# A change to a kernel

A Trainium2 kernel in Tile for eight cores. Each change is traced through the code before it is run; then its result is given, and at the end why.

## The inputs

From the reference program:

~~~python
kernel_name = 'mk_macaron_d2_jaxref_r8_a8c8f8'
~~~

The reference program's inputs, by name, type and shape, before any split over the cores:

~~~text
L0_attn_x: bfloat16 [1, 2048, 128]
L0_attn_Wq: bfloat16 [128, 128]
L0_attn_Wk: bfloat16 [128, 128]
L0_attn_Wv: bfloat16 [128, 128]
L0_attn_Wo: bfloat16 [128, 128]
L0_ffn_Wr: bfloat16 [8, 128]
L0_ffn_We: bfloat16 [8, 128, 128]
L1_attn_Wq: bfloat16 [128, 128]
L1_attn_bq: bfloat16 [128]
L1_attn_Wk: bfloat16 [128, 128]
L1_attn_bk: bfloat16 [128]
L1_attn_Wv: bfloat16 [128, 128]
L1_attn_bv: bfloat16 [128]
L1_attn_Wo: bfloat16 [128, 128]
L1_attn_bo: bfloat16 [128]
L1_ffn_Wr: bfloat16 [128, 8]
L1_ffn_br: bfloat16 [8]
L1_ffn_W1: bfloat16 [8, 128, 512]
L1_ffn_b1: bfloat16 [8, 512]
L1_ffn_W2: bfloat16 [8, 512, 128]
L1_ffn_b2: bfloat16 [8, 128]
~~~

## The kernel

This version passes the check below.

~~~python
import concourse.bass as bass
from concourse import mybir
F32 = mybir.dt.float32
BF = mybir.dt.bfloat16
U32 = mybir.dt.uint32
ALU = mybir.AluOpType
AF = mybir.ActivationFunctionType
AX = mybir.AxisListType
GROUPS = [list(range(8))]
E_PE, E_ACT, E_DVE = mybir.EngineType.PE, mybir.EngineType.Activation, mybir.EngineType.DVE
SHARD = ("core_a", "core_b", "hbm")
def input_shard_spec():
    return {"L0_attn_x": (None, SHARD, None)}
def kernel(tc, ins, outs):
    nc = tc.nc
    PE, DVE, ACT, POOL, SP = nc.tensor, nc.vector, nc.scalar, nc.gpsimd, nc.sync
    out = outs[0]
    SYNC = mybir.DependencyInfo(mybir.DependencyClass.Sync, mybir.DependencyReason.DATA)
    ACT.preload_act_table_set("natural_log_exp_and_others")
    pid_pe = PE.partition_id()
    with tc.sbuf_pool(name="sb", bufs=1) as sb, tc.psum_pool(name="ps", bufs=1) as pp:
        BANK = 2048
        uid = [0]
        def T(shape, dt=F32, name=None):
            uid[0] += 1
            n = f"{name or 't'}_{uid[0]}"
            return sb.tile(shape, dt, name=n, tag=n)
        def P(shape, bank, dt=F32, name=None):
            uid[0] += 1
            n = f"{name or 'p'}_{uid[0]}"
            return pp.tile(shape, dt, name=n, tag=n, offset=bank * BANK)
        def table(name, after, before=()):
            i = ACT.preload_act_table_set(name)
            tc.add_manual_dep(i.ins, after.ins.name, SYNC, reason="table order")
            return i
        def load(shape, src, name, eng=SP, dt=BF):
            t = T(shape, dt, name)
            i = eng.dma_start(out=t[:], in_=src)
            return t, i
        xin, _ = load([128, 2, 128], ins["L0_attn_x"].rearrange("o (p c) d -> p (o c) d", c=2), "xin")
        wr0, _ = load([8, 128], ins["L0_ffn_Wr"][:, :], "wr0")
        we, _ = load([128, 8, 128], ins["L0_ffn_We"].rearrange("e d f -> d e f"), "we")
        sq = {}
        for n in ["L0_attn_Wk", "L0_attn_Wv", "L0_attn_Wq", "L0_attn_Wo"]:
            sq[n], _ = load([128, 128], ins[n][:, :], n)
        late = []
        def load_late(shape, src, name):
            t, i = load(shape, src, name)
            late.append(i)
            return t
        for n in ["L1_attn_Wk", "L1_attn_Wv", "L1_attn_Wq", "L1_attn_Wo"]:
            sq[n] = load_late([128, 128], ins[n][:, :], n)
        wr1 = load_late([128, 8], ins["L1_ffn_Wr"][:, :], "wr1")
        w1 = load_late([128, 8, 512], ins["L1_ffn_W1"].rearrange("e d h -> d e h"), "w1")
        cols = T([128, 3], BF, "cols")
        for j, n in enumerate(["L1_attn_bq", "L1_attn_bk", "L1_attn_bv"]):
            late.append(SP.dma_start(out=cols[:, j : j + 1], in_=ins[n].rearrange("(p o) -> p o", o=1)))
        bo_row = load_late([1, 128], ins["L1_attn_bo"].rearrange("(o d) -> o d", o=1), "bo_row")
        br_row = load_late([1, 8], ins["L1_ffn_br"].rearrange("(o d) -> o d", o=1), "br_row")
        b1 = load_late([8, 512], ins["L1_ffn_b1"][:, :], "b1")
        b2 = load_late([8, 128], ins["L1_ffn_b2"][:, :], "b2")
        w2 = T([128, 8, 4, 128], BF, "w2")
        w2_dma = SP.dma_start(out=w2[:], in_=ins["L1_ffn_W2"].rearrange("e (p k) f -> p e k f", k=4))
        dz = T([128, 512], BF, "dz")
        DVE.memset(dz[:], 0.0)
        ident = T([128, 128], BF, "ident")
        DVE.memset(ident[:], 0.0)
        POOL.affine_select(out=ident[:], in_=ident[:], pattern=[[-1, 128]], compare_op=ALU.not_equal, fill=1.0, base=0, channel_multiplier=1)
        iota8 = T([128, 8], F32, "iota8")
        POOL.iota(iota8[:], pattern=[[1, 8]], base=0, channel_multiplier=0, allow_small_or_imprecise_dtypes=True)
        J = T([128, 8, 128], BF, "J")
        DVE.memset(J[:], -1.0)
        for ee in range(8):
            POOL.affine_select(out=J[:, ee], in_=J[:, ee], pattern=[[-1, 128]], compare_op=ALU.not_equal, fill=float(ee), base=0, channel_multiplier=1)
        ones = T([128, 128], BF, "ones")
        DVE.memset(ones[:], 1.0)
        upper = T([128, 128], BF, "upper")
        POOL.memset(upper[:], 0.0)
        POOL.affine_select(out=upper[:], in_=upper[:], pattern=[[-1, 128]], compare_op=ALU.is_ge, fill=1.0, base=0, channel_multiplier=1)
        before = T([8, 8, 128], BF, "before")
        POOL.memset(before[:], 0.0)
        POOL.affine_select(out=before[:], in_=before[:], pattern=[[-1, 8], [0, 128]], compare_op=ALU.is_ge, fill=1.0, base=0, channel_multiplier=1)
        eps5 = T([128, 1], F32, "eps5")
        POOL.memset(eps5[:], 1e-5)
        mhalf = T([128, 2], F32, "mhalf")
        POOL.memset(mhalf[:], -0.5)
        eps6 = T([128, 1], F32, "eps6")
        POOL.memset(eps6[:], 1e-6)
        hm = T([128, 16], F32, "hm")
        POOL.memset(hm[:], 1.0)
        POOL.affine_select(out=hm[:], in_=hm[:], pattern=[[-8, 16]], compare_op=ALU.is_ge, fill=0.0, base=0, channel_multiplier=1)
        POOL.affine_select(out=hm[:], in_=hm[:], pattern=[[8, 16]], compare_op=ALU.is_ge, fill=0.0, base=7, channel_multiplier=-1)
        v9 = T([128, 2, 16, 9], BF, "v9")
        hmb = T([128, 16], BF, "hmb")
        hm4 = T([128, 4], F32, "hm4")
        hv = hm[:].rearrange("p (g j) -> p g j", j=4)
        hs = T([128, 2, 4], F32, "hs")
        v9all = T([128, 8, 2, 16, 9], BF, "v9all")
        def more_constants(after):
            ops = [POOL.memset(v9[:], 1.0), POOL.tensor_copy(hmb[:], hm[:])]
            ops.append(POOL.tensor_tensor(out=hs[:], in0=hv[:, 0:2], in1=hv[:, 2:4], op=ALU.add))
            ops.append(POOL.tensor_tensor(out=hm4[:], in0=hs[:, 0], in1=hs[:, 1], op=ALU.add))
            for i in range(8):
                ops.append(POOL.memset(v9all[:, i], 1.0))
            for i in ops:
                tc.add_manual_dep(i.ins, after.ins.name, SYNC, reason="after the first exchange")
        x = T([128, 2, 128], F32, "x")
        pw = P([128, 8], 7, BF, "pw")
        PE.transpose(pw[:], wr0[:], ident[0:8, 0:8])
        wr0T = T([128, 8], BF, "wr0T")
        ACT.copy(wr0T[:], pw[:])
        def transposed(names, bank, after=None):
            pw = P([128, 4, 128], bank, BF, "pw")
            for j, n in enumerate(names):
                i = PE.transpose(pw[:, j, :], sq[n][:], ident[:])
                if after is not None:
                    tc.add_manual_dep(i.ins, after.ins.name, SYNC, reason="off the critical path")
            t = T([128, 4, 128], BF, "wT")
            ACT.copy(t[:], pw[:])
            return t
        def b3(ap, n):
            return ap.unsqueeze(2).to_broadcast([ap.shape[0], ap.shape[1], n])
        io28 = iota8[:].unsqueeze(1).to_broadcast([128, 2, 8])
        def warm(k, lhsT, bank):
            t = P([128, 512], bank, F32, "warm")
            for _ in range(k):
                PE.matmul(t[:], lhsT, dz[:], start=True, stop=True)
        class Norm:
            def __init__(self, xt, cs=(0, 1), bank=6):
                self.xt, self.cs, self.bank = xt, cs, bank
                self.a, self.b = cs[0], cs[-1] + 1
                st = T([128, 2, 6], F32, "st")
                self.mv = T([128, 2, 2], F32, "mv")
                for c in cs:
                    DVE.bn_stats(st[:, c, :], xt[:, c, :])
                for c in cs:
                    DVE.bn_aggr(self.mv[:, c, :], st[:, c, :])
            def centred(self):
                self.xc = T([128, 2, 128], BF, "xc")
                self.xcT = T([128, 2, 128], BF, "xcT")
                pt = P([128, 2, 128], self.bank, BF, "pt")
                for c in self.cs:
                    DVE.tensor_scalar(self.xc[:, c, :], self.xt[:, c, :], self.mv[:, c, 0:1], None, ALU.subtract)
                    PE.transpose(pt[:, c, :], self.xc[:, c, :], ident[:])
                DVE.tensor_copy(self.xcT[:, self.a : self.b], pt[:, self.a : self.b])
                return self
            def rstd(self):
                ln = T([128, 2], F32, "ln")
                self.rs = T([128, 2], F32, "rs")
                s = slice(self.a, self.b)
                ACT.activation(ln[:, s], self.mv[:, s, 1], AF.Ln, bias=eps5[:])
                self.rs_op = ACT.activation(self.rs[:, s], ln[:, s], AF.Exp, scale=-0.5)
                return self
            def rstd_pool(self):
                ve = T([128, 2], F32, "ve")
                self.rs = T([128, 2], F32, "rs")
                s = slice(self.a, self.b)
                DVE.tensor_single_scalar(ve[:, s], self.mv[:, s, 1], 1e-5, ALU.add)
                POOL.tensor_tensor(out=self.rs[:, s], in0=ve[:, s], in1=mhalf[:, s], op=ALU.pow)
                return self
            def scaled(self):
                self.xn = T([128, 2, 128], BF, "xn")
                for c in self.cs:
                    DVE.tensor_scalar(self.xn[:, c, :], self.xt[:, c, :], self.mv[:, c, 0:1], self.rs[:, c : c + 1], ALU.subtract, ALU.mult)
                return self
            def transposes(self, bank):
                self.pt2 = P([128, 2, 128], bank, BF, "pt")
                for c in self.cs:
                    PE.transpose(self.pt2[:, c, :], self.xn[:, c, :], ident[:])
                return self
            def scaledT(self, bank):
                self.transposes(bank)
                self.xnT = T([128, 2, 128], BF, "xnT")
                DVE.tensor_copy(self.xnT[:, self.a : self.b], self.pt2[:, self.a : self.b])
                return self
        def moe0(xt, w0, extra):
            n = Norm(xt)
            warm(w0, dz[:, 0:128], 5)
            n.rstd()
            n.centred()
            warm(1, n.xc[:, 0, :], 5)
            lg = P([128, 2, 8], 7, F32, "lg")
            for c in range(2):
                PE.matmul(lg[:, c, :], n.xcT[:, c, :], wr0T[:], start=True, stop=True)
            ys = T([128, 2, 8, 128], BF, "ys")
            def experts(c, hf):
                y = P([128, 4, 128], 2 * c + hf, F32, "y")
                PE.matmul(y[:], n.xcT[:, c, :], we[:, 4 * hf : 4 * hf + 4, :], start=True, stop=True)
                ACT.copy(ys[:, c, 4 * hf : 4 * hf + 4, :], y[:])
            experts(0, 0)
            experts(0, 1)
            m8 = T([128, 2, 8], F32, "m8")
            ix = T([128, 2, 8], U32, "ix")
            for c in range(2):
                DVE.max(m8[:, c, :], lg[:, c, :])
            for c in range(2):
                DVE.max_index(ix[:, c, :], m8[:, c, :], lg[:, c, :])
            eq = T([128, 2, 2, 8], BF, "eq")
            for k in range(2):
                DVE.tensor_tensor(out=eq[:, :, k, :], in0=io28, in1=b3(ix[:, :, k], 8), op=ALU.is_equal)
            pc = P([1, 8], 7, F32, "pc")
            for j in range(4):
                PE.matmul(pc[:], ones[:, 0:1], eq[:, j % 2, j // 2, :], start=j == 0, stop=j == 3)
            experts(1, 0)
            ixf = T([128, 2, 2], F32, "ixf")
            d = T([128, 2], F32, "d")
            DVE.tensor_tensor(out=d[:], in0=m8[:, :, 1], in1=m8[:, :, 0], op=ALU.subtract)
            DVE.tensor_copy(ixf[:], ix[:, :, 0:2])
            DVE.tensor_tensor(out=d[:], in0=d[:], in1=n.rs[:], op=ALU.mult)
            e = T([128, 2], F32, "e")
            ACT.activation(e[:], d[:], AF.Exp)
            D = T([128, 2, 2, 8, 128], BF, "D")
            DVE.tensor_scalar(D[:, 0, 0], J[:], ixf[:, 0, 0:1], None, ALU.is_equal)
            cnt = T([1, 8], BF, "cnt")
            DVE.tensor_copy(cnt[:], pc[:])
            allc = T([8, 8], BF, "allc")
            with tc.collective(replica_groups=GROUPS, shared_outs=[allc[:]], sems=1) as cc:
                inc = cc.remote_dma_broadcast_einops(allc[:], cnt[:], remote_sem=cc.sems[0], repeat="R p e -> S (R p) e")
                cc.wait_inc(cc.sems[0], inc, acquire=[allc[:]])
            s = T([128, 2], F32, "s")
            ga = T([128, 2, 2], F32, "ga")
            g = T([128, 4, 8], F32, "g")
            DVE.tensor_scalar(s[:], e[:], 2.0, 2.0, ALU.mult, ALU.add)
            DVE.tensor_scalar(D[:, 0, 1], J[:], ixf[:, 0, 1:2], None, ALU.is_equal)
            DVE.reciprocal(s[:], s[:])
            DVE.tensor_scalar(D[:, 1, 0], J[:], ixf[:, 1, 0:1], None, ALU.is_equal)
            DVE.tensor_tensor(out=ga[:, :, 0], in0=s[:], in1=n.rs[:], op=ALU.mult)
            DVE.tensor_scalar(D[:, 1, 1], J[:], ixf[:, 1, 1:2], None, ALU.is_equal)
            DVE.tensor_tensor(out=ga[:, :, 1], in0=ga[:, :, 0], in1=e[:], op=ALU.mult)
            DVE.tensor_tensor(out=g[:], in0=eq[:].rearrange("p c k e -> p (c k) e"), in1=b3(ga[:].rearrange("p c k -> p (c k)"), 8), op=ALU.mult)
            experts(1, 1)
            pos = P([128, 2, 8], 4, F32, "pos")
            for c in range(2):
                for j in range(4):
                    PE.matmul(pos[:, c, :], upper[:], eq[:, j // 2, j % 2, :], start=c + j == 0, stop=False, skip_group_check=True)
                if c == 1:
                    for k in range(2):
                        PE.matmul(pos[:, 1, :], ident[:], eq[:, 0, k, :], start=False, stop=False, skip_group_check=True)
            sel = [P([128, 2, 128], 6 + c, F32, "sel") for c in range(2)]
            def choose(c, k):
                for ee in range(8):
                    PE.matmul(sel[c][:, k, :], D[:, c, k, ee, :], ys[:, c, ee, :], start=ee + k == 0, stop=ee == 7, skip_group_check=True)
            choose(0, 0)
            choose(0, 1)
            choose(1, 0)
            for c in range(2):
                PE.matmul(pos[:, c, :], before[:, bass.ds(pid_pe, 1), :], allc[:], start=False, stop=True, skip_group_check=True)
            choose(1, 1)
            extra(n)
            gk = T([128, 2, 2, 8], F32, "gk")
            gv = g[:].rearrange("p (c k) e -> p c k e", k=2)
            for k in range(2):
                fin = DVE.scalar_tensor_tensor(out=gk[:, :, k], in0=pos[:], scalar=769.0, in1=gv[:, :, k], op0=ALU.is_lt, op1=ALU.mult)
            gs = T([128, 2, 2], F32, "gs")
            DVE.tensor_reduce(gs[:], gk[:], axis=AX.X, op=ALU.add)
            for k in range(2):
                for c in range(2):
                    DVE.scalar_tensor_tensor(out=x[:, c, :], in0=sel[c][:, k, :], scalar=gs[:, c, k : k + 1], in1=(xt if k == 0 else x)[:, c, :], op0=ALU.mult, op1=ALU.add)
            return fin
        def linattn(xt, w):
            n = Norm(xt)
            warm(3, dz[:, 0:128], 0)
            n.rstd().centred()
            warm(1, n.xc[:, 0, :], 0)
            pka = P([128, 2, 128], 5, F32, "pka")
            pkb = P([128, 2, 128], 4, F32, "pkb")
            pv = P([128, 2, 128], 3, F32, "pv")
            for c in range(2):
                PE.matmul(pka[:, c, :], n.xcT[:, c, :], w[:, 0, :], start=True, stop=True)
            for c in range(2):
                PE.matmul(pkb[:, c, :], n.xcT[:, c, :], w[:, 0, :], start=True, stop=True)
            for c in range(2):
                PE.matmul(pv[:, c, :], n.xcT[:, c, :], w[:, 1, :], start=True, stop=True)
            n.scaled().transposes(6)
            warm(3, n.xc[:, 0, :], 0)
            ek = T([128, 2, 128], F32, "ek")
            rk = T([128, 2, 128], F32, "rk")
            kf = T([128, 2, 128], BF, "kf")
            for c in range(2):
                ACT.activation(ek[:, c], pka[:, c], AF.Exp, scale=n.rs[:, c : c + 1])
                DVE.tensor_scalar(rk[:, c], pkb[:, c], n.rs[:, c : c + 1], 0.0, ALU.mult, ALU.max)
            for c in range(2):
                ACT.mul(v9[:, c, :, 0:8], pv[:, c].rearrange("p (h m) -> p h m", m=8), n.rs[:, c : c + 1])
            DVE.scalar_tensor_tensor(out=kf[:], in0=rk[:], scalar=1.0, in1=ek[:], op0=ALU.add, op1=ALU.min)
            pkk = P([128, 16, 9], 7, F32, "pkk")
            for c in range(2):
                PE.matmul(pkk[:], kf[:, c, :], v9[:, c, :, :], start=c == 0, stop=c == 1)
            n.xnT = T([128, 2, 128], BF, "xnT")
            DVE.tensor_copy(n.xnT[:], n.pt2[:])
            pqa = P([128, 256], 2, F32, "pqa")
            pqb = P([128, 256], 1, F32, "pqb")
            PE.matmul(pqa[:], w[:, 2, :], n.xnT[:], start=True, stop=True)
            PE.matmul(pqb[:], w[:, 2, :], n.xnT[:], start=True, stop=True)
            warm(4, n.xc[:, 0, :], 0)
            tm = T([128, 16, 9], F32, "tm")
            DVE.tensor_tensor(out=tm[:], in0=pkk[:], in1=b3(hm[:], 9), op=ALU.mult)
            kvc = T([128, 9], F32, "kvc")
            DVE.tensor_reduce(kvc[:], tm[:].rearrange("p h m -> p m h"), axis=AX.X, op=ALU.add)
            allk = T([128, 8, 9], F32, "allk")
            with tc.collective(replica_groups=GROUPS, shared_outs=[allk[:]], sems=1) as cc:
                inc = cc.remote_dma_broadcast_einops(allk[:], kvc[:], remote_sem=cc.sems[0], repeat="R p e -> S p R e")
                cc.wait_inc(cc.sems[0], inc, acquire=[allk[:]])
            eq = T([128, 256], F32, "eq")
            rq = T([128, 256], F32, "rq")
            qf = T([128, 256], BF, "qf")
            ACT.activation(eq[:], pqa[:], AF.Exp)
            DVE.tensor_single_scalar(rq[:], pqb[:], 0.0, ALU.max)
            DVE.scalar_tensor_tensor(out=qf[:], in0=rq[:], scalar=1.0, in1=eq[:], op0=ALU.add, op1=ALU.min)
            kvs = T([128, 9], F32, "kvs")
            got = DVE.tensor_reduce(kvs[:], allk[:].rearrange("p r m -> p m r"), axis=AX.X, op=ALU.add)
            ksb = T([128, 16, 8], BF, "ksb")
            DVE.tensor_scalar(ksb[:], b3(hm[:], 8), kvs[:, 8:9], None, ALU.mult)
            kvb = T([128, 16, 8], BF, "kvb")
            DVE.tensor_tensor(out=kvb[:], in0=b3(hm[:], 8), in1=kvs[:, 0:8].unsqueeze(1).to_broadcast([128, 16, 8]), op=ALU.mult)
            pd = P([128, 256], 5, F32, "pd")
            PE.matmul(pd[:], ksb[:], qf[:], start=True, stop=True)
            pn = P([128, 256], 4, F32, "pn")
            PE.matmul(pn[:], kvb[:], qf[:], start=True, stop=True)
            warm(3, ksb[:].rearrange("p h m -> p (h m)"), 0)
            den = T([128, 256], F32, "den")
            ACT.activation(den[:], pd[:], AF.Ln, bias=eps6[:])
            rden = T([128, 256], F32, "rden")
            at = T([128, 2, 128], BF, "at")
            po = [P([128, 128], 2 + c, F32, "po") for c in range(2)]
            for c in range(2):
                cs = slice(128 * c, 128 * c + 128)
                ACT.activation(rden[:, cs], den[:, cs], AF.Exp, scale=-1.0)
                DVE.tensor_tensor(out=at[:, c, :], in0=pn[:, cs], in1=rden[:, cs], op=ALU.mult)
                PE.matmul(po[c][:], at[:, c, :], w[:, 3, :], start=True, stop=True)
            for c in range(2):
                DVE.tensor_tensor(out=xt[:, c, :], in0=po[c][:], in1=xt[:, c, :], op=ALU.add)
            return got
        w1v = w1[:].rearrange("d e (p k) -> d e k p", k=4)
        b1v = b1[:].rearrange("e (p k) -> e k p", k=4)
        class Moe1:
            def __init__(self, xt, c):
                self.xt, self.c = xt, c
                self.D = T([128, 8, 128], BF, "D1")
                self.xm = T([128, 8, 128], BF, "xm")
                self.ys = T([128, 8, 128], BF, "ys1")
            def copy(self, eng, o, i):
                if eng == "A":
                    ACT.copy(o, i)
                else:
                    DVE.tensor_copy(o, i)
            def logits(self, n, bank):
                c = self.c
                self.n = n
                self.pl = P([128, 8], bank, F32, "pl")
                PE.matmul(self.pl[:], n.xcT[:, c, :], wr1[:], start=True, stop=True)
                self.lg = T([128, 8], F32, "lg1")
                DVE.scalar_tensor_tensor(out=self.lg[:], in0=self.pl[:], scalar=n.rs[:, c : c + 1], in1=brb[:], op0=ALU.mult, op1=ALU.add)
            def top1(self):
                self.m8 = T([128, 8], F32, "m8")
                DVE.max(self.m8[:], self.lg[:])
            def top1_index(self):
                self.ix = T([128, 8], U32, "ix")
                DVE.max_index(self.ix[:], self.m8[:], self.lg[:])
            def top1_float(self):
                self.ixf = T([128, 1], F32, "ixf")
                DVE.tensor_copy(self.ixf[:], self.ix[:, 0:1])
            def select(self, j):
                DVE.tensor_scalar(self.D[:, 4 * j : 4 * j + 4], J[:, 4 * j : 4 * j + 4], self.ixf[:], None, ALU.is_equal)
            def onehot(self):
                self.Mb = T([128, 8], BF, "Mb")
                DVE.tensor_scalar(self.Mb[:], iota8[:], self.ixf[:], None, ALU.is_equal)
            def onehotT(self, bank, eng):
                pmt = P([8, 128], bank, F32, "pmt")
                PE.matmul(pmt[:], self.Mb[:], ident[:], start=True, stop=True)
                self.MT = T([8, 128], BF, "MT")
                self.copy(eng, self.MT[:], pmt[:])
            def mask(self, j, bank, eng):
                pm = P([128, 4, 128], bank, F32, "pm")
                PE.matmul(pm[:], self.n.xn[:, self.c, :], self.D[:, 4 * j : 4 * j + 4, :], start=True, stop=True)
                self.copy(eng, self.xm[:, 4 * j : 4 * j + 4, :], pm[:])
            def up(self, bank, experts):
                if experts[0] == 0:
                    self.ph = P([128, 4, 128], bank, F32, "ph")
                for ee in experts:
                    for k in range(4):
                        PE.matmul(self.ph[:, k], w1v[:, ee, k, :], self.xm[:, ee], start=ee + k == 0, stop=False, skip_group_check=True)
            def up_bias(self):
                for k in range(4):
                    PE.matmul(self.ph[:, k], b1v[:, k, :], self.MT[:], start=False, stop=True, skip_group_check=True)
            def act(self):
                self.h = T([128, 4, 128], BF, "h")
                return ACT.activation(self.h[:], self.ph[:], AF.Gelu)
            def down(self, lo, hi, bank, eng):
                y = P([128, hi - lo, 128], bank, F32, "y1")
                for k in range(4):
                    PE.matmul(y[:], self.h[:, k, :], w2[:, lo:hi, k, :], start=k == 0, stop=k == 3)
                return lambda: self.copy(eng, self.ys[:, lo:hi, :], y[:])
            def combine(self, bank, o):
                pc = P([128, 128], bank, F32, "pcomb")
                PE.matmul(pc[:], self.MT[:], b2[:], start=True, stop=False)
                for ee in range(8):
                    PE.matmul(pc[:], self.D[:, ee, :], self.ys[:, ee, :], start=False, stop=ee == 7)
                DVE.scalar_tensor_tensor(out=o, in0=pc[:], scalar=0.5, in1=self.xt[:, self.c, :], op0=ALU.mult, op1=ALU.add)
        kT = None
        cst = {}
        def transposed(names, bank):
            pw = P([128, 4, 128], bank, BF, "pw")
            for j, n in enumerate(names):
                PE.transpose(pw[:, j, :], sq[n][:], ident[:])
            t = T([128, 4, 128], BF, "wT")
            ACT.copy(t[:], pw[:])
            return t
        def extra_a(n):
            cst["wA"] = transposed(["L0_attn_Wk", "L0_attn_Wv", "L0_attn_Wq", "L0_attn_Wo"], 5)
        def extra_b(n):
            cst["wB"] = transposed(["L1_attn_Wk", "L1_attn_Wv", "L1_attn_Wq", "L1_attn_Wo"], 5)
        with tc.manual_schedule(engines={E_PE, E_ACT, E_DVE}):
            fin = moe0(xin, 6, extra_a)
            more_constants(fin)
            for i in late:
                tc.add_manual_dep(i.ins, fin.ins.name, SYNC, reason="after the first exchange")
            got = linattn(x, cst["wA"])
            tc.add_manual_dep(w2_dma.ins, got.ins.name, SYNC, reason="after the second exchange")
            moe0(x, 3, extra_b)
        wB = cst["wB"]
        pb = P([128, 2, 128], 5, F32, "pb")
        PE.matmul(pb[0:1, 0, :], cols[:, 2:3], wB[:, 3, :], start=True, stop=True)
        PE.matmul(pb[:, 1, 0:8], ones[0:1, :], br_row[:], start=True, stop=True)
        brow = T([1, 128], BF, "brow")
        bvo = T([1, 128], F32, "bvo")
        colf = T([128, 2], F32, "colf")
        brb = T([128, 8], F32, "brb")
        bqm = T([128, 4], F32, "bqm")
        def small_constants():
            DVE.tensor_tensor(out=brow[:], in0=bvo[:], in1=bo_row[:], op=ALU.add)
            DVE.tensor_copy(colf[:], cols[:, 0:2])
            DVE.tensor_scalar(bqm[:], hm4[:], colf[:, 0:1], None, ALU.mult)
        kT = T([128, 8, 2, 128], BF, "kT")
        qb = T([128, 2, 128], BF, "qb")
        qm = T([128, 2, 4, 128], BF, "qm")
        xall = [None, None]
        an = [T([128, 16, 8], BF, "an") for _ in range(2)]
        kmx = T([16, 2, 4], F32, "kmx")
        qmx = T([16, 2], F32, "qmx")
        xo = T([128, 2, 128], BF, "xo")
        def keys(c, slots, src):
            pk = P([128, 2, 2, 128], 7, F32, "pk")
            m = len(slots)
            for j, i in enumerate(slots):
                PE.matmul(pk[:, 0, j, :], wB[:, 0, :], src(i), start=True, stop=True)
            for j, i in enumerate(slots):
                PE.matmul(pk[:, 1, j, :], src(i), wB[:, 1, :], start=True, stop=True)
            i = slots[0]
            DVE.tensor_scalar(kT[:, i : i + m, c, :], pk[:, 0, 0:m], colf[:, 1:2], None, ALU.add)
            return lambda: DVE.tensor_copy(v9all[:, i : i + m, c, :, 0:8], pk[:, 1, 0:m].rearrange("p i (h m) -> p i h m", m=8))
        def more_keys(c, slots):
            keys(c, slots, lambda i: xall[c][:, bass.ds((pid_pe + i) % 8, 1), :])()
        def send(n, c):
            xa = T([128, 8, 128], BF, "xall")
            with tc.collective(replica_groups=GROUPS, shared_outs=[xa[:]], sems=1) as cc:
                inc = cc.remote_dma_broadcast_einops(xa[:], n.xnT[:, c, :], remote_sem=cc.sems[0], repeat="R p e -> S p R e")
                cc.wait_inc(cc.sems[0], inc, acquire=[xa[:]])
            xall[c] = xa
        def queries(n, c, bank, bank2):
            pq = P([128, 128], bank, F32, "pq1")
            PE.matmul(pq[:], wB[:, 2, :], n.xnT[:, c, :], start=True, stop=True)
            if bank2 is not None:
                pa = P([128, 128], bank2, F32, "pq2")
                PE.matmul(pa[:], wB[:, 2, :], n.xnT[:, c, :], start=True, stop=True)
                for j in (2, 3):
                    ACT.activation(qm[:, c, j, :], pa[:], AF.Identity, bias=bqm[:, j : j + 1], scale=hm4[:, j : j + 1])
            DVE.tensor_scalar(qb[:, c], pq[:], colf[:, 0:1], None, ALU.add)
            for j in range(2 if bank2 is not None else 4):
                DVE.tensor_scalar(qm[:, c, j, :], qb[:, c], hm4[:, j : j + 1], None, ALU.mult)
        entries = [(hf, c, i, hq) for hf in range(2) for c in range(2) for i in range(8) for hq in range(4)]
        units = [(entries[0:3], 0), (entries[3:4], 3)]
        nbank = 0
        for lo, hi in ((4, 64), (64, 128)):
            for j in range(lo, hi, 3):
                units.append((entries[j : min(j + 3, hi)], nbank))
                nbank = 3 - nbank
        lastA = [u for u, (es_, _) in enumerate(units) if es_[0][0] == 0][-1]
        po = [P([128, 16, 9], 6, F32, "po"), None]
        ess = {}
        started = [False, False]
        def scores(u):
            ent, b0 = units[u]
            m = len(ent)
            pS = P([128, m, 4, 128], b0, F32, "pS")
            for j, (hf, c, i, hq) in enumerate(ent):
                r = slice(32 * hq, 32 * hq + 32)
                PE.matmul(pS[:, j], kT[r, i, c, :], qm[r, hf, :, :], start=True, stop=True)
            es = sb.tile([128, 3, 4, 128], BF, name=f"es_{u}", tag="es", bufs=4)
            ess[u] = es
            return ACT.activation(es[:, 0:m], pS[:], AF.Exp, scale=8.0 ** -0.5)
        def av(u):
            es = ess.pop(u)
            for j, (hf, c, i, hq) in enumerate(units[u][0]):
                for h4 in range(4):
                    hh = 4 * hq + h4
                    PE.matmul(po[hf][:, hh, :], es[:, j, h4, :], v9all[:, i, c, hh, :],
                              start=not started[hf], stop=(i == 7 and c == 1), skip_group_check=True)
                    started[hf] = True
        def squares(src, n):
            t = T([128, n], BF, "sq")
            DVE.tensor_tensor(out=t[:], in0=src, in1=src, op=ALU.mult)
            return t
        def sums(t, n, dst):
            ps = P([16, n], 7, F32, "psq")
            PE.matmul(ps[:], hmb[:], t[:], start=True, stop=True)
            DVE.tensor_reduce(dst, ps[:], axis=AX.X, op=ALU.max)
        def divide(hf, p):
            rd = T([128, 16], F32, "rd")
            DVE.reciprocal(rd[:], p[:, :, 8])
            DVE.tensor_tensor(out=an[hf][:], in0=p[:, :, 0:8], in1=b3(rd[:], 8), op=ALU.mult)
        ef = T([128, 16, 128], BF, "ef")
        eT = T([128, 16, 128], BF, "eT")
        mx = T([128, 1], F32, "mx")
        mx4 = T([128, 4], F32, "mx4")
        qh = T([128, 128], BF, "qh")
        acc = T([128, 16, 9], F32, "acc")
        def true_max(hf):
            ks = kT[:].rearrange("p i c t -> p (i c t)")
            with tc.For_i(0, 16) as j:
                hh = bass.ds(j, 1)
                DVE.tensor_scalar(qh[:], qb[:, hf], hm[:, hh], None, ALU.mult)
                for b in range(4):
                    pS = P([128, 512], 6, F32, "pF")
                    PE.matmul(pS[:], qh[:], ks[:, 512 * b : 512 * b + 512], start=True, stop=True)
                    DVE.tensor_reduce(mx4[:, b : b + 1], pS[:], axis=AX.X, op=ALU.max)
                DVE.tensor_reduce(mx[:], mx4[:], axis=AX.X, op=ALU.max)
                DVE.tensor_single_scalar(mx[:], mx[:], -(8.0 ** -0.5), ALU.mult)
                for b in range(4):
                    pS = P([128, 512], 6, F32, "pF")
                    PE.matmul(pS[:], qh[:], ks[:, 512 * b : 512 * b + 512], start=True, stop=True)
                    ACT.activation(ef[:, 4 * b : 4 * b + 4].rearrange("p c k -> p (c k)"), pS[:], AF.Exp, bias=mx[:], scale=8.0 ** -0.5)
                    pT = P([128, 4, 128], 7, BF, "pT")
                    for ch in range(4):
                        PE.transpose(pT[:, ch, :], ef[:, 4 * b + ch, :], ident[:])
                    DVE.tensor_copy(eT[:, 4 * b : 4 * b + 4], pT[:])
                pf = P([128, 9], 6, F32, "pf")
                for ch in range(16):
                    PE.matmul(pf[:], eT[:, ch, :], v9all[:, ch // 2, ch % 2, hh, :], start=ch == 0, stop=ch == 15)
                DVE.tensor_copy(acc[:, hh, :], pf[:])
            divide(hf, acc)
        flag = []
        def check():
            pr = T([16, 3], F32, "pr")
            DVE.tensor_reduce(pr[:, 0:1], kmx[:].rearrange("p c j -> p (c j)"), axis=AX.X, op=ALU.max)
            DVE.tensor_reduce(pr[:, 1:2], qmx[:], axis=AX.X, op=ALU.max)
            DVE.tensor_tensor(out=pr[:, 2:3], in0=pr[:, 0:1], in1=pr[:, 1:2], op=ALU.mult)
            ok = T([16, 1], BF, "ok")
            DVE.tensor_single_scalar(ok[:], pr[:, 2:3], 8.0 * 75.0 * 75.0, ALU.is_le)
            return ok
        def check2(ok):
            pf = P([1, 1], 7, F32, "pflag")
            PE.matmul(pf[:], ok[:], ones[0:16, 0:1], start=True, stop=True)
            fl = T([1, 1], mybir.dt.int32, "fl")
            DVE.tensor_copy(fl[:], pf[:])
            return fl
        def guard(hf):
            with tc.If(flag[0] < 16):
                true_max(hf)
        def project_out(hf, banks):
            pt = P([128, 128], banks[0], BF, "pt")
            PE.transpose(pt[:], an[hf][:].rearrange("p h m -> p (h m)"), ident[:])
            aT = T([128, 128], BF, "aT")
            DVE.tensor_copy(aT[:], pt[:])
            return aT
        def project_out2(hf, banks, aT):
            px = P([128, 128], banks[1], F32, "px")
            PE.matmul(px[:], ones[0:1, 0:128], brow[:], start=True, stop=False)
            PE.matmul(px[:], aT[:], wB[:, 3, :], start=False, stop=True)
            DVE.tensor_tensor(out=x[:, hf, :], in0=px[:], in1=x[:, hf, :], op=ALU.add)
        with tc.manual_schedule(engines={E_PE, E_ACT, E_DVE}):
            A, B = Moe1(x, 0), Moe1(x, 1)
            ACT.copy(brb[:], pb[:, 1, 0:8])
            ACT.copy(bvo[:], pb[0:1, 0, :])
            n = Norm(x)
            warm(5, dz[:, 0:128], 4)
            n.rstd().centred()
            n.xn = T([128, 2, 128], BF, "xn")
            def xn(c):
                DVE.tensor_scalar(n.xn[:, c, :], x[:, c, :], n.mv[:, c, 0:1], n.rs[:, c : c + 1], ALU.subtract, ALU.mult)
            warm(1, n.xc[:, 0, :], 4)
            xn(0)
            A.logits(n, 6)
            B.logits(n, 7)
            warm(6, n.xc[:, 0, :], 4)
            A.top1()
            B.top1()
            A.top1_index()
            B.top1_index()
            A.top1_float()
            B.top1_float()
            A.select(0)
            A.mask(0, 0, "A")
            A.select(1)
            A.mask(1, 1, "A")
            A.onehot()
            xn(1)
            B.select(0)
            B.select(1)
            B.onehot()
            warm(2, n.xc[:, 0, :], 4)
            A.up(5, (0, 1, 2, 3))
            A.onehotT(6, "A")
            B.mask(0, 2, "D")
            B.mask(1, 3, "A")
            B.onehotT(7, "D")
            A.up(5, (4, 5, 6, 7))
            A.up_bias()
            A.act()
            B.up(4, (0, 1, 2, 3))
            small_constants()
            A.down(0, 4, 0, "D")()
            A.down(4, 8, 1, "A")()
            B.up(4, (4, 5, 6, 7))
            B.up_bias()
            A.combine(6, x[:, 0, :])
            g = B.act()
            table("natural_log_exp_and_others", g)
            B.down(0, 4, 2, "A")()
            nA = Norm(x, (0,)).rstd_pool()
            B.down(4, 8, 3, "A")()
            nA.scaled().scaledT(6)
            send(nA, 0)
            vA = keys(0, [0], lambda i: nA.xnT[:, 0, :])
            queries(nA, 0, 6, 1)
            B.combine(5, x[:, 1, :])
            vA()
            steps = {}
            def at_step(u, f):
                steps.setdefault(u, []).append(f)
            st = {}
            def b_norm():
                st["n"] = Norm(x, (1,)).rstd_pool()
            def b_send():
                st["n"].scaled().scaledT(7)
                send(st["n"], 1)
            def b_own():
                queries(st["n"], 1, 7, None)
                keys(1, [0], lambda i: st["n"].xnT[:, 1, :])()
            at_step(0, b_norm)
            at_step(1, lambda: more_keys(0, [1, 2]))
            at_step(2, b_send)
            at_step(3, lambda: more_keys(0, [3, 4]))
            at_step(4, lambda: more_keys(0, [5, 6]))
            at_step(6, b_own)
            at_step(8, lambda: more_keys(0, [7]))
            at_step(9, lambda: more_keys(1, [1, 2]))
            at_step(11, lambda: more_keys(1, [3, 4]))
            at_step(13, lambda: more_keys(1, [5, 6]))
            at_step(14, lambda: more_keys(1, [7]))
            jobs = [(kT[:, 2 * j : 2 * j + 2, c, :], 256, kmx[:, c, j : j + 1]) for c in range(2) for j in range(4)]
            jobs += [(qb[:, c], 128, qmx[:, c : c + 1]) for c in range(2)]
            sq_t = {}
            for m, (src, w, dst) in enumerate(jobs):
                lo = 9 + m if m < 4 else 12 + m // 2
                at_step(lo, lambda m=m, src=src, w=w: sq_t.__setitem__(m, squares(src, w)))
                at_step(lo + 1 if m < 4 else 11 + m, lambda m=m, w=w, dst=dst: sums(sq_t[m], w, dst))
            at_step(21, lambda: st.__setitem__("ok", check()))
            at_step(22, lambda: st.__setitem__("fl", check2(st["ok"])))
            A2, B2 = Moe1(x, 0), Moe1(x, 1)
            LAG = 2
            def fin_A():
                divide(0, po[0])
                guard(0)
            u0 = lastA + LAG
            at_step(u0 - 1, lambda: flag.append(nc.values_load(st["fl"][:], min_val=0, max_val=16)))
            at_step(u0, fin_A)
            at_step(u0 + 1, lambda: st.__setitem__("aT", project_out(0, (6, 6))))
            at_step(u0 + 2, lambda: project_out2(0, (6, 6), st["aT"]))
            def a_norm():
                st["a"] = Norm(x, (0,), 6)
                st["a"].rstd()
                st["a"].centred().scaled()
            at_step(u0 + 3, a_norm)
            at_step(u0 + 4, lambda: A2.logits(st["a"], 6))
            def a_route():
                A2.top1()
                A2.top1_index()
                A2.top1_float()
                A2.select(0)
                A2.select(1)
                A2.onehot()
            at_step(u0 + 5, a_route)
            at_step(u0 + 6, lambda: A2.onehotT(6, "D"))
            at_step(u0 + 7, lambda: A2.mask(0, 6, "D"))
            at_step(u0 + 8, lambda: A2.mask(1, 6, "D"))
            for ee in range(8):
                at_step(u0 + 10 + ee, lambda ee=ee: A2.up(6, (ee,)))
            at_step(u0 + 18, lambda: A2.up_bias())
            for u in range(len(units)):
                last_exp = scores(u)
                if u >= LAG:
                    av(u - LAG)
                for f in steps.pop(u, []):
                    f()
                if u == lastA + LAG - 1:
                    po[1] = P([128, 16, 9], 7, F32, "po")
            for f in [f for u in sorted(steps) for f in steps[u]]:
                f()
            b0 = units[-1][1]
            wb = b0 + 1
            fb = [b for b in range(6) if b not in (b0, wb)]
            av(len(units) - 2)
            warm(3, ident[:], wb)
            av(len(units) - 1)
            table("gelu_and_others", last_exp)
            g = A2.act()
            divide(1, po[1])
            warm(1, ident[:], wb)
            guard(1)
            aT = project_out(1, (fb[0], fb[1]))
            A2.down(0, 4, fb[2], "A")()
            project_out2(1, (fb[0], fb[1]), aT)
            A2.down(4, 8, fb[3], "A")()
            n = Norm(x, (1,), fb[0]).rstd_pool()
            n.centred()
            B2.logits(n, fb[1])
            n.scaled()
            warm(2, n.xc[:, 1, :], wb)
            B2.top1()
            A2.combine(6, xo[:, 0, :])
            B2.top1_index()
            B2.top1_float()
            B2.select(0)
            B2.select(1)
            B2.onehot()
            B2.mask(0, fb[2], "A")
            B2.mask(1, fb[3], "D")
            B2.onehotT(fb[1], "A")
            B2.up(b0, range(8))
            B2.up_bias()
            B2.act()
            warm(2, n.xc[:, 1, :], wb)
            for j, (bank, eng) in enumerate(zip((fb[0], fb[1], fb[2], fb[3]), "ADAD")):
                B2.down(2 * j, 2 * j + 2, bank, eng)()
            B2.combine(6, xo[:, 1, :])
        xg = T([128, 8, 2, 128], BF, "xg")
        outv = out.rearrange("o (r p c) d -> p (o r) c d", r=8, c=2)
        with tc.collective(replica_groups=GROUPS, shared_outs=[xg[:]], sems=2) as cc:
            for c in range(2):
                inc = cc.remote_dma_broadcast_einops(xg[:, :, c, :], xo[:, c, :], remote_sem=cc.sems[c], repeat="R p d -> S p R d")
                cc.wait_inc(cc.sems[c], inc, acquire=[xg[:, :, c, :]])
        SP.dma_start(out=outv, in_=xg[:])
~~~

## The check

Each version is built for the chip and then run in the instruction-level simulator with its race detector on. The run must end, and the outputs must be finite and agree with the reference within bounds. A version can fail by a data race, a semaphore race, a deadlock, NaN or inf, wrong values, a read of memory that it has not written, or a refusal by the build. The simulator fills memory that was never written with NaN and refuses most reads of bytes that still belong to an earlier tile. Tile gives a tile its slot at its first write; tiles of one tag take their slots in the order in which the code first writes them, while other ready work may be reordered; a deadlock over slots is found when the kernel is built.

## Change 1, to the kernel above

~~~diff
--- before.py
+++ after.py
@@ -391,10 +391,19 @@
                     PE.matmul(y[:], self.h[:, k, :], w2[:, lo:hi, k, :], start=k == 0, stop=k == 3)
                 return lambda: self.copy(eng, self.ys[:, lo:hi, :], y[:])
             def combine(self, bank, o):
-                pc = P([128, 128], bank, F32, "pcomb")
-                PE.matmul(pc[:], self.MT[:], b2[:], start=True, stop=False)
-                for ee in range(8):
-                    PE.matmul(pc[:], self.D[:, ee, :], self.ys[:, ee, :], start=False, stop=ee == 7)
+                self.combine1(bank)
+                self.combine2()
+                self.residual(o)
+            def combine1(self, bank):
+                self.pc = P([128, 128], bank, F32, "pcomb")
+                PE.matmul(self.pc[:], self.MT[:], b2[:], start=True, stop=False)
+                for ee in range(4):
+                    PE.matmul(self.pc[:], self.D[:, ee, :], self.ys[:, ee, :], start=False, stop=False)
+            def combine2(self):
+                for ee in range(4, 8):
+                    PE.matmul(self.pc[:], self.D[:, ee, :], self.ys[:, ee, :], start=False, stop=ee == 7)
+            def residual(self, o):
+                pc = self.pc
                 DVE.scalar_tensor_tensor(out=o, in0=pc[:], scalar=0.5, in1=self.xt[:, self.c, :], op0=ALU.mult, op1=ALU.add)
         kT = None
         cst = {}
@@ -610,9 +619,12 @@
             small_constants()
             A.down(0, 4, 0, "D")()
             A.down(4, 8, 1, "A")()
-            B.up(4, (4, 5, 6, 7))
+            A.combine1(6)
+            B.up(4, (4,))
+            A.combine2()
+            A.residual(x[:, 0, :])
+            B.up(4, (5, 6, 7))
             B.up_bias()
-            A.combine(6, x[:, 0, :])
             g = B.act()
             table("natural_log_exp_and_others", g)
             B.down(0, 4, 2, "A")()
@@ -644,16 +656,15 @@
             at_step(6, b_own)
             at_step(8, lambda: more_keys(0, [7]))
             at_step(9, lambda: more_keys(1, [1, 2]))
-            at_step(11, lambda: more_keys(1, [3, 4]))
-            at_step(13, lambda: more_keys(1, [5, 6]))
+            at_step(10, lambda: more_keys(1, [3, 4]))
+            at_step(12, lambda: more_keys(1, [5, 6]))
             at_step(14, lambda: more_keys(1, [7]))
-            jobs = [(kT[:, 2 * j : 2 * j + 2, c, :], 256, kmx[:, c, j : j + 1]) for c in range(2) for j in range(4)]
-            jobs += [(qb[:, c], 128, qmx[:, c : c + 1]) for c in range(2)]
+            jobs = [(qb[:, c], 128, qmx[:, c : c + 1]) for c in range(2)]
+            jobs += [(kT[:, 2 * j : 2 * j + 2, c, :], 256, kmx[:, c, j : j + 1]) for c in range(2) for j in range(4)]
             sq_t = {}
             for m, (src, w, dst) in enumerate(jobs):
-                lo = 9 + m if m < 4 else 12 + m // 2
-                at_step(lo, lambda m=m, src=src, w=w: sq_t.__setitem__(m, squares(src, w)))
-                at_step(lo + 1 if m < 4 else 11 + m, lambda m=m, w=w, dst=dst: sums(sq_t[m], w, dst))
+                at_step(10 + m, lambda m=m, src=src, w=w: sq_t.__setitem__(m, squares(src, w)))
+                at_step(11 + m, lambda m=m, w=w, dst=dst: sums(sq_t[m], w, dst))
             at_step(21, lambda: st.__setitem__("ok", check()))
             at_step(22, lambda: st.__setitem__("fl", check2(st["ok"])))
             A2, B2 = Moe1(x, 0), Moe1(x, 1)
@@ -700,24 +711,24 @@
             wb = b0 + 1
             fb = [b for b in range(6) if b not in (b0, wb)]
             av(len(units) - 2)
-            warm(3, ident[:], wb)
             av(len(units) - 1)
             table("gelu_and_others", last_exp)
-            g = A2.act()
             divide(1, po[1])
-            warm(1, ident[:], wb)
+            warm(2, ident[:], wb)
             guard(1)
+            ACT.preload_act_table_set("gelu_and_others")
             aT = project_out(1, (fb[0], fb[1]))
-            A2.down(0, 4, fb[2], "A")()
+            A2.act()
             project_out2(1, (fb[0], fb[1]), aT)
-            A2.down(4, 8, fb[3], "A")()
             n = Norm(x, (1,), fb[0]).rstd_pool()
+            yA = A2.down(0, 4, fb[2], "A")
             n.centred()
+            yA()
             B2.logits(n, fb[1])
+            yA = A2.down(4, 8, fb[3], "A")
             n.scaled()
-            warm(2, n.xc[:, 1, :], wb)
+            yA()
             B2.top1()
-            A2.combine(6, xo[:, 0, :])
             B2.top1_index()
             B2.top1_float()
             B2.select(0)
@@ -725,6 +736,7 @@
             B2.onehot()
             B2.mask(0, fb[2], "A")
             B2.mask(1, fb[3], "D")
+            A2.combine(6, xo[:, 0, :])
             B2.onehotT(fb[1], "A")
             B2.up(b0, range(8))
             B2.up_bias()
~~~

### Trace

Step 1. The hunks in order.
- `combine` becomes `combine1`, `combine2` and `residual`, joined through `self.pc`; the bank argument and the 1 + 8 matmuls stay.
- First MoE body: `A.combine1(6)`, `B.up(4, (4,))`, `A.combine2()`, `A.residual(...)`, `B.up(4, (5, 6, 7))` replace one `B.up(4, (4, 5, 6, 7))` and a later `A.combine(6, ...)`. Banks 6 and 4.
- Step table: `more_keys(1, [3, 4])` moves from 11 to 10 and `more_keys(1, [5, 6])` from 13 to 12. `jobs` puts the two `qb` entries first; squares go to step 10 + m and sums to 11 + m. Bank 7, `kmx`, `qmx`.
- Tail: `warm(3, ident[:], wb)` is removed, `A2.act()` moves from before `divide(1, po[1])` to after `guard(1)`, a second preload of `gelu_and_others` is added, and the downs are split from their copies. Banks 6, 7 and `fb`.
- Tail, later: `A2.combine(6, xo[:, 0, :])` moves to after `B2.mask(1, fb[3], "D")`.

Step 2. Does the split accumulate the same sum? `combine1` opens with the `b2` matmul at start=True and adds ee 0 to 3; `combine2` adds 4 to 7 and stops at 7. That is nine matmuls in one bank. Between the halves sits `B.up(4, (4,))`, which goes on with an open group in bank 4. The Trainium skill's PSUM page says that a `first_mm` clears bits of its own bank only, so bank 6 opening does not disturb bank 4. `self.ph` is created only when `experts[0] == 0`, so the calls with (4,) and (5, 6, 7) keep the tile, and `start=ee + k == 0` is false in both.

Step 3. Are the operands of the early combine written? `A.ys` 0 to 3 is copied from bank 0 by DVE and 4 to 7 from bank 1 by ACT, both before `A.combine1(6)`. `A.MT` comes from `A.onehotT(6, "A")`, whose copy also ends the earlier use of bank 6. `residual` writes `x[:, 0, :]`; the next reader is `Norm(x, (0,))` and B touches only column 1. This hunk holds.

Step 4. The unit numbers are needed next. Units 0 and 1 take entries 0 to 3; `range(4, 64, 3)` gives 20 units, 2 to 21; `range(64, 128, 3)` gives 22 units, 22 to 43. So `lastA` = 21 and `u0` = 23. `nbank` is 0 again after 20 toggles, unit 22 has bank 0, and unit 43 has bank 3 with a single entry.

Step 5. Do the moved keys and jobs still find their data? `b_own` at step 6 writes `qb[:, 1]` and slot 0 of c = 1; slots 1 to 7 are written at 9, 10, 12 and 14. Job m = 0 squares `qb[:, 0]` at 10, m = 2 squares kT c = 0 at 12 (all written by 8), m = 6 squares kT c = 1 at 16, and m = 9 squares at 19 and sums at 20. `check()` at 21 therefore reads full `kmx` and `qmx`. For the scores, entry 44 (c = 1, i = 3) falls in unit 15, entry 52 in unit 18 and entry 60 in unit 20, each later than its keys. The `pos` argument to `jobs` destinations travels with each tuple, so the reordering cannot cross `kmx` and `qmx`.

Step 6. Bank 7 in the same window: `pk`, `psq`, then `pflag` at 22 are each read by DVE before the next is written, in one code order on PE and DVE. `po[1]` is made after step 22 and first written by `av(22)` at u = 24. No cycle arises here.

Step 7. Now the tail. `b0` = 3, `wb` = 4, `fb` = [0, 1, 2, 5]. Which tile holds bank 6 when the tail starts? `at_step(u0 + 10 + ee, ... A2.up(6, (ee,)))` puts `A2.ph`, `P([128, 4, 128], bank, F32, "ph")`, in bank 6 at steps 33 to 40, and `up_bias` adds at 41. It is 4 × 128 × 4 = 2048 bytes, the whole bank. Its only reader is `ACT.activation(self.h[:], self.ph[:], AF.Gelu)` in `act`.

Step 8. Does anything else claim bank 6 before that reader? The new order is `divide(1, po[1])`, `warm(2, ident[:], wb)`, `guard(1)`, the preload, `project_out`, `A2.act()`. `guard(1)` emits `true_max(1)` inside `tc.If(flag[0] < 16)`. Its body has `pS = P([128, 512], 6, F32, "pF")` and `pf = P([128, 9], 6, F32, "pf")`, both at offset 6 × 2048, plus `pT` in bank 7. The bank 7 claim is satisfied: `divide(1, po[1])` is the last reader of `po[1]` and stands before the guard.

Step 9. The bank 6 claim is followed through. The first `pF` write, on PE inside the If, needs the bytes of `ph`, which are freed only after its last accessor, `A2.act()`. That activation is on ACT, after the If in code order. The region is under `tc.manual_schedule(engines={E_PE, E_ACT, E_DVE})`, so on ACT the guard's block, with its Exp activations, stands ahead of the Gelu. The Exp reads `pS`, which PE cannot write until `ph` is released. Thus `pF` waits for the Gelu, and the Gelu stands behind the If containing `pF`. An If block is scheduled as one unit, so nothing after it can slip inside.

Step 10. Could the runtime flag rescue it? With normal inputs `flag[0]` is probably 16 and the branch is skipped, but slots for the body are assigned when the kernel is built, so the cycle exists whatever the flag holds. `guard(0)` shows the contrast: at u = 23 `divide(0, po[0])` has freed bank 6, and A2 writes it only from step 27 on. Before the change, `g = A2.act()` preceded `guard(1)`, which freed bank 6 there also.

Step 11. Remaining places. The extra preload restores the Gelu set after a possible Exp in the guard, so the table is right. `A2.down(0, 4, fb[2], "A")` in bank 2 and the second in bank 5 are copied before `B2.mask` takes those banks; `Norm(x, (1,), fb[0])` reuses bank 0 after `aT` is copied. `A2.combine(6, ...)` comes after the Gelu and before `B2.combine(6, ...)`. None adds a fault.

Step 12. One fault stands and it does not depend on data or timing: the `pF` tiles of `true_max(1)` need bank 6 while `A2.ph` holds it, and the release comes later in the fixed order. The forecast is a deadlock over slots, met while building and ahead of any simulated value.

Verdict before the run: it deadlocks (chance of passing: 4 in 100).

### Result

The version deadlocked.

~~~text
concourse.bass_interp.DeadlockException: Deadlock detected!
Tile pF_361_2036 (needed by I-2022, BassTileConditionalBlock from kernel.py::566) is waiting for a slot of tag 'pF_361' (without tag= or offset=, a tile's tag is its name) of pool 'ps' (bufs=1); live tiles on the bytes of that tag's free slots: ph_348_1784.
If tiles on the same bytes must be live at the same time, give one of them other bytes, for example with offset= or a larger ring window.
Core 0, ins I-2107, InstLoadActFuncSet from kernel.py::719 deadlocked waiting for instruction I-2022, BassTileConditionalBlock from kernel.py::566 to start in instruction I-2107
Core 0, ins I-2109, InstMatmult from kernel.py::570 deadlocked waiting for instruction I-2106, InstTensorTensor from kernel.py::519 to complete in instruction I-2109
Core 0, ins I-2109, InstMatmult from kernel.py::570 deadlocked waiting for instruction I-2022, BassTileConditionalBlock from kernel.py::566 to start in instruction I-2109
Core 0, ins I-2111, InstTensorCopy from kernel.py::572 deadlocked waiting for instruction I-2109, InstMatmult from kernel.py::570 to complete in instruction I-2111
Core 0, ins I-2111, InstTensorCopy from kernel.py::572 deadlocked waiting for instruction I-2022, BassTileConditionalBlock from kernel.py::566 to start in instruction I-2111
Core 0, ins I-2113, InstActivation from kernel.py::387 deadlocked waiting for instruction I-2107, InstLoadActFuncSet from kernel.py::719 to start in instruction I-2113
Core 0, ins I-2115, InstMatmult from kernel.py::576 deadlocked waiting for instruction I-2109, InstMatmult from kernel.py::570 to start in instruction I-2115
Core 0, ins I-2116, InstMatmult from kernel.py::577 deadlocked waiting for instruction I-2111, InstTensorCopy from kernel.py::572 to complete in instruction I-2116
Core 0, ins I-2116, InstMatmult from kernel.py::577 deadlocked waiting for instruction I-2115, InstMatmult from kernel.py::576 to start in instruction I-2116
[cut]
~~~

## Trying a fix

Step 9 found this fault: `ph_348_1784` is `A2.ph`, `pF_361_2036` is the bank 6 tile inside block I-2022, and I-2113 is the late Gelu. The repair gives `true_max(1)` bank 5, `fb[3]`, idle after unit 41's Exp, for `pF` and `pf`; `A2.act()` stays late.

~~~diff
--- before.py
+++ after.py
@@ -524,5 +524,5 @@
         qh = T([128, 128], BF, "qh")
         acc = T([128, 16, 9], F32, "acc")
-        def true_max(hf):
+        def true_max(hf, bank):
             ks = kT[:].rearrange("p i c t -> p (i c t)")
             with tc.For_i(0, 16) as j:
@@ -530,5 +530,5 @@
                 DVE.tensor_scalar(qh[:], qb[:, hf], hm[:, hh], None, ALU.mult)
                 for b in range(4):
-                    pS = P([128, 512], 6, F32, "pF")
+                    pS = P([128, 512], bank, F32, "pF")
                     PE.matmul(pS[:], qh[:], ks[:, 512 * b : 512 * b + 512], start=True, stop=True)
                     DVE.tensor_reduce(mx4[:, b : b + 1], pS[:], axis=AX.X, op=ALU.max)
@@ -536,5 +536,5 @@
                 DVE.tensor_single_scalar(mx[:], mx[:], -(8.0 ** -0.5), ALU.mult)
                 for b in range(4):
-                    pS = P([128, 512], 6, F32, "pF")
+                    pS = P([128, 512], bank, F32, "pF")
                     PE.matmul(pS[:], qh[:], ks[:, 512 * b : 512 * b + 512], start=True, stop=True)
                     ACT.activation(ef[:, 4 * b : 4 * b + 4].rearrange("p c k -> p (c k)"), pS[:], AF.Exp, bias=mx[:], scale=8.0 ** -0.5)
@@ -543,5 +543,5 @@
                         PE.transpose(pT[:, ch, :], ef[:, 4 * b + ch, :], ident[:])
                     DVE.tensor_copy(eT[:, 4 * b : 4 * b + 4], pT[:])
-                pf = P([128, 9], 6, F32, "pf")
+                pf = P([128, 9], bank, F32, "pf")
                 for ch in range(16):
                     PE.matmul(pf[:], eT[:, ch, :], v9all[:, ch // 2, ch % 2, hh, :], start=ch == 0, stop=ch == 15)
@@ -563,7 +563,7 @@
             DVE.tensor_copy(fl[:], pf[:])
             return fl
-        def guard(hf):
+        def guard(hf, bank=6):
             with tc.If(flag[0] < 16):
-                true_max(hf)
+                true_max(hf, bank)
         def project_out(hf, banks):
             pt = P([128, 128], banks[0], BF, "pt")
@@ -716,5 +716,5 @@
             divide(1, po[1])
             warm(2, ident[:], wb)
-            guard(1)
+            guard(1, fb[3])
             ACT.preload_act_table_set("gelu_and_others")
             aT = project_out(1, (fb[0], fb[1]))
~~~

With `b0` = 3 the last scores use bank 3 and `warm` uses bank 4, so bank 5 is free at the second guard, and `A2.down(4, 8, fb[3], "A")` takes it only afterwards. `guard(0)` keeps bank 6 behind `divide(0, po[0])`. Nothing in the second block then needs `ph`. No space is added. The risk left is a second fault, in the reordered tail or key steps, that the build stop hid. Chance of passing: 88 in 100.

The patched version passed the check.

The run confirms that the patched version builds and passes; it was not run on a chip. The patch cures the fault: `pF` and `pf` of the second guard lie in bank 5, and `ph` keeps bank 6. It adds no wait on `ph` and keeps the whole change. `A2.act()` before `guard(1)` would also mend it, but gives up the late Gelu. Whether the run took the guarded branch is not shown.

## Why change 1 failed

The rule is that of tiles placed by offset: a first write waits for the last use of the tiles written earlier on its bytes. It comes from Tile's slot rule, and the message applies it to this pair. The messages close the cycle: I-2022 needs the bytes that `ph` holds, the Gelu I-2113 that would release them waits for the table load I-2107 to start, and I-2107 waits for I-2022 to start.

On a chip. The build stops while the instructions are being ordered, so no program exists and nothing reaches a chip.

The trace in hindsight. Steps 7 to 9 decided it: `ph` in bank 6, the `pF` claim, and the Gelu behind the If on ACT. Step 10's claim that the cycle does not depend on the flag is settled, since the build stopped. Its "With normal inputs `flag[0]` is probably 16" is a guess that no run shows, but carries no weight.

Recounts agree: `lastA` = 21, `u0` = 23, units 0 to 43, `b0` = 3, `wb` = 4, `fb` = [0, 1, 2, 5], `up` at steps 33 to 40, `up_bias` at 41. Step 11 looked for further faults in the tail and found none; the patched version passed with those lines unchanged.

One step is false in part. Step 5 speaks of a `pos` argument to the `jobs` destinations; there is none. Each tuple of `jobs` holds a source, a width and a destination, bound as `src`, `w` and `dst`, and it is `dst` that travels with the tuple, so the conclusion on `kmx` and `qmx` stands.

To carry over. When a tile's last reader is moved past a conditional block under a fixed engine order, list every PSUM bank that the block's body claims, and check that none still belongs to a tile whose release now comes after the block.
